# A change to a kernel

A Trainium2 kernel in Tile for eight cores. Each change is traced through the code before it is run; then its result is given, and at the end why.

## The kernel

This version passes the check below. Parts that the changes do not touch are left out, as marked.

~~~python
import functools
from contextlib import ExitStack
import ml_dtypes
import numpy as np
from concourse import bass, mybir
from concourse.libnrt import (
    PhysicalAddress,
    get_dma_mask_from_physical,
    logical_to_physical_core_id,
)
from concourse.kernels.custom_comms.operand import DstId, remote_transfer
from concourse.kernels.custom_comms.subchip_allgather import plan
AF = mybir.ActivationFunctionType
ALU = mybir.AluOpType
AX = mybir.AxisListType
# ... lines 16 to 18 left out
def input_shard_spec():
    batch = ("core_a", "core_b")
    chip = ("core_a", "core_b", "hbm")
# ... lines 22 to 31 left out
def _tables():
# ... lines 33 to 42 left out
    mask = np.where(k <= q, 0.0, -1e30).astype(np.float32)
# ... lines 44 to 46 left out
    return np.concatenate([perm, mask, np.cos(fr), np.sin(fr)], axis=1).astype(ml_dtypes.bfloat16)
def kernel(tc, ins, outs):
    nc = tc.nc
    out = outs[0]
    with ExitStack() as es:
        sb = es.enter_context(tc.sbuf_pool(name="sb", bufs=1))
# ... lines 53 to 61 stand in the diff
            return ps.tile(shape, dt, name=tag, tag=tag, bufs=bufs)
        def misc(shape, dt=F32):
            return PT(shape, dt, "misc", 2)
        v, a, g, t = nc.vector, nc.scalar, nc.gpsimd, nc.tensor
        wsum_all = S([16, 8, 2], F32, "wsum_all")
        w_all = S([128, 8, 2048], BF16, "w_all")
        ot_all = S([128, 2, 2, 256], BF16, "ot_all")
        g_all = S([128, 2, 2, 256], BF16, "g_all")
# ... lines 70 to 127 stand in the diff
        delta = S([128, 2, 512], F32, "delta")
        uown = S([128, 2, 512], BF16, "uown")
        negA = S([128, 2, 16], F32, "negA")
        duT = S([128, 2, 4, 128], BF16, "duT")
        cbc = S([128, 16, 512], BF16, "cbc")
        st6 = S([128, 4, 6], F32, "st6")
        mv = S([128, 4, 2], F32, "mv")
        wabs = S([128, 2], F32, "wabs")
        scr = S([128, 1024], BF16, "scr")
        vaug = S([128, 4, 8, 33], BF16, "vaug")
        wsum = S([16, 2], F32, "wsum")
# ... lines 139 to 145 stand in the diff
            v.tensor_scalar(ve[:, 0:n], src, scale, eps, ALU.mult, ALU.add)
            g.tensor_tensor(dst, ve[:, 0:n], phalf[:, 0:n], ALU.pow)
        xnT = S([128, 4, 512], BF16, "xnT")
        qk = S([128, 2, 2, 512], BF16, "qk")
# ... lines 150 to 157 stand in the diff
        thr = S([128, 2], F32, "thr")
        nthr = S([128, 2], F32, "nthr")
        w_mine = S([128, 2048], BF16, "w_mine")
        tern = S([128, 2, 2, 1024], BF16, "tern")
        cdr = dr.tile([16, 512], BF16, name="cdr")
        def pair_exchange(src, dst, part, sem):
            runs = len(src)
            for arm in tc.SwitchCoreId([E.Pool], n=NODE):
                me = plan(2, arm.node_id_4 & 1)[arm.pa.phys]
                tr = []
                for to, w in enumerate(me.writes):
                    pa = PhysicalAddress.from_phys(w.dst)
                    eng = [e_ for e_ in range(16) if w.engines >> e_ & 1]
                    per = len(eng) // runs
                    for q_ in range(runs):
                        tr.append(remote_transfer(
                            dst_ids=[DstId(rid=pa.rid, pnc=pa.pnc)],
                            dma_engine_mask=sum(1 << e_ for e_ in eng[q_ * per:(q_ + 1) * per]),
                            remote_sem=sem.sem,
                            src=src[q_][:, to * 256:(to + 1) * 256],
                            dst=part(me.rank, q_),
                        ))
                cc.remote_dma_fused(tr)
            cc.wait_inc(sem, 16, acquire=dst)
        cw = convw[:].rearrange("p t k -> p (t k)")
        def inproj(e):
            p = misc([128, 512])
            for d in range(2):
                t.matmul(p[:], inT[:, d, e * 128:(e + 1) * 128], ctxT[:, d, :], start=d == 0, stop=d == 1)
            v.tensor_copy(xin[:, e, 4:516], p[:])
        def conv(e):
            p2 = PT([128, 512], F32, "dbu", 2)
            for k in range(4):
                t.matmul(p2[:], dg[:, e * 4 + k, :], xin[:, e, 1 + k:513 + k], start=k == 0, stop=k == 3)
            a.activation(u[:, e, :], p2[:], AF.Silu, bias=convb32[:, e:e + 1])
        def xdbl(e):
            t.matmul(pd[:], xpT[:, e, :], u[:, e, :], start=e == 0, stop=e == 3)
        def bn(i):
            v.bn_stats(st6[:, i, :], x_t[:, i, :])
            v.bn_aggr(mv[:, i, :], st6[:, i, :])
        def xn_transpose(d):
            p = PT([128, 4, 128], BF16, "st", 3)
            for i in range(4):
                t.transpose(p[:, i, :], xn[:, i, d * 128:(d + 1) * 128], ident[:])
            a.copy(xnT[:, d, :], p[:])
# ... lines 203 to 209 stand in the diff
            cc.wait_inc(cc.sems[0], 16, acquire=[wsum_all[:]])
        def weight_scale():
            p = misc([128, 16])
            t.matmul(p[:], ones16[0:16, :], wsum_all[:].rearrange("p r f -> p (r f)"), start=True, stop=True)
            v.tensor_reduce(gam[:], p[:].rearrange("p (r f) -> p f r", f=2), AX.X, ALU.add)
            v.tensor_scalar(gam[:], gam[:], 1.0 / (16.0 * 1048576.0), None, ALU.mult)
            v.tensor_scalar(thr[:], gam[:], 1e-6, 0.5, ALU.add, ALU.mult)
            v.tensor_scalar(nthr[:], gam[:], 1e-6, -0.5, ALU.add, ALU.mult)
        def weight_signs(j, w):
            wf = w[:].rearrange("p t d -> p (t d)")
            v.tensor_scalar(tern[:, j, 0, :], wf, thr[:, j:j + 1], None, ALU.is_gt)
            v.tensor_scalar(tern[:, j, 1, :], wf, nthr[:, j:j + 1], -1.0, ALU.is_lt, ALU.mult)
        def weight_transpose(j, r):
            p = PT([128, 4, 128], F32, "st", 3)
            for c in range(4):
                if j == 0:
                    k, i = 2 * r + c // 2, c % 2
                    off = i * 512 + k * 128
                else:
# ... lines 229 to 235 stand in the diff
        units = [(0, 0), (1, 0), (0, 1), (1, 1)]
# ... lines 237 to 243 stand in the diff
            a.copy(raws[i][:], p[:])
        def qk_mul(i):
            rcs[i] = wk.tile([128, 2, 512], BF16, name="rc", tag="rc", bufs=2)
# ... lines 247 to 271 stand in the diff
                c0 += n_
            a.activation(e_[:], p[:], AF.Exp, scale=float(1.0 / np.sqrt(32.0)))
        def attend(hh):
            po = misc([128, 4, 2, 33])
            for m in range(2):
                for i in range(4):
                    for j in range(i + 1):
                        t.matmul(po[:, i, m, :], pt[hh, m, j][:, (i - j) * 128:(i - j + 1) * 128], vaug[:, j, m * 4 + hh, :],
                                 start=j == 0, stop=j == i)
            v.reciprocal(rec[:, hh, :, :], po[:, :, :, 32])
            v.tensor_tensor(on[:].rearrange("p i (m h c) -> p i m h c", m=2, h=4)[:, :, :, hh, :], po[:, :, :, 0:32],
                            rec[:, hh, :, :].unsqueeze(3).to_broadcast([128, 4, 2, 32]), ALU.mult)
        def o_transpose(m):
            p = misc([128, 4, 128], BF16)
            for i in range(4):
                t.transpose(p[:, i, :], on[:, i, m * 128:(m + 1) * 128], ident[:])
            a.copy(otT[:, m, :], p[:])
        def o_exchange():
            pair_exchange([otT[:, 0, :], otT[:, 1, :]], [ot_all[:]], lambda r, q_: ot_all[:, r, q_, :], cc.sems[2])
        x1, zn = {}, {}
        def x1_mm(i):
            p = PT([128, 512], F32, "st", 3)
            t.matmul(p[:], ident[:], xown[:, i, :], start=True, stop=False)
            for s_ in range(2):
                for m in range(2):
                    t.matmul(p[:], ot_all[:, s_, m, i * 128:(i + 1) * 128], wo[:, 2 * s_ + m, :],
                             start=False, stop=(s_ + m) == 2)
            x1[i] = p
        def z_stats(i):
            s6 = wk.tile([128, 6], F32, name="s6")
            m2 = wk.tile([128, 2], F32, name="m2")
            v.bn_stats(s6[:], x1[i][:])
            v.bn_aggr(m2[:], s6[:])
            rz = wk.tile([128, 1], F32, name="rz")
            rsqrt(rz[:], m2[:, 1:2], 1e-5)
            v.tensor_scalar(rz[:], rz[:], 0.5, None, ALU.mult)
            nz = wk.tile([128, 1], F32, name="nz")
            v.scalar_tensor_tensor(nz[:], m2[:, 0:1], -1.0, rz[:], ALU.mult, ALU.mult)
            zn[i] = rz, nz
        def z_silu(i):
            rz, nz = zn[i]
            zh = wk.tile([128, 512], BF16, name="zh", tag="w1", bufs=2)
            th = wk.tile([128, 512], BF16, name="th", tag="w2", bufs=2)
            a.activation(zh[:], x1[i][:], AF.Identity, bias=nz[:], scale=rz[:])
            a.activation(th[:], x1[i][:], AF.Tanh, bias=nz[:], scale=rz[:])
            v.scalar_tensor_tensor(szt[:, i, :], th[:], 1.0, zh[:], ALU.add, ALU.mult)
        def g_exchange(e):
            pair_exchange([gt[:, e, :]], [g_all[:, :, e, :]], lambda r, q_: g_all[:, r, e, :], cc.sems[3 + e])
# ... lines 320 to 338 left out
        def scan_out(k):
            e, n = divmod(k, 16)
            if n == 0:
                yps[e] = PT([128, 512], F32, "y", 1)
                t.matmul(yps[e][:], diagD[:, e, :], uown[:, e, :], start=True, stop=False)
            t.matmul(yps[e][:], ident[:], prs[k][:], start=False, stop=n == 15)
            if k == 15:
                v.tensor_copy(yd[:], yps[0][:])
        def build_dB(i, eng):
            b_ = bT[:, :, 2 * i:2 * i + 2].rearrange("p c n -> p n c").unsqueeze(3).to_broadcast([128, 2, 4, 128])
            if eng is g:
                g.affine_select(dB[:, 2 * i:2 * i + 2, :, :], b_, [[0, 2], [0, 4], [-1, 128]], ALU.is_equal, 0.0,
                                base=0, channel_multiplier=1)
            else:
                v.tensor_tensor(dB[:, 2 * i:2 * i + 2, :, :], ident[:].unsqueeze(1).unsqueeze(1).to_broadcast([128, 2, 4, 128]),
# ... lines 354 to 367 stand in the diff
            for src, dst in ((ctx_t, ctxT), (inw, inT)):
                for d in range(2):
                    p = misc([128, 512], BF16)
                    for l in range(4):
                        t.transpose(p[:, l * 128:(l + 1) * 128], src[:, l, d * 128:(d + 1) * 128], ident[:])
                    if d == 0:
                        v.tensor_copy(dst[:, d, :], p[:])
                    else:
                        a.copy(dst[:, d, :], p[:])
            for e in range(4):
                g.affine_select(dg[:, 4 * e:4 * e + 4, :], cw[:, 4 * e:4 * e + 4].unsqueeze(2).to_broadcast([128, 4, 128]),
                                [[0, 4], [-1, 128]], ALU.is_equal, 0.0, base=0, channel_multiplier=1)
            v.tensor_copy(convb32[:], convb[:])
            pd = PT([48, 512], F32, "y", 1)
# ... lines 382 to 453 stand in the diff
                    scan_decay(0)
# ... lines 455 to 489 stand in the diff
                scan(k, k in (1, 3, 5, 8, 31))
                if k < 30:
                    scan_decay(k + 2)
                if k >= 2:
                    scan_out(k - 2)
                for step in work.get(k, []):
                    step()
            scan_out(30)
            scan_out(31)
# ... lines 499 to 506 stand in the diff
                r, first = arm.logical % 8, phys(0)
                mask = [get_dma_mask_from_physical(phys(s), first) for s in range(8)]
# ... lines 509 to 626 stand in the diff
~~~

## The check

Each version is built for the chip and then run in the instruction-level simulator with its race detector on. The run must end, and the outputs must be finite and agree with the reference within bounds. A version can fail by a data race, a semaphore race, a deadlock, NaN or inf, wrong values, a read of memory that it has not written, or a refusal by the build. The simulator fills memory that was never written with NaN and refuses most reads of bytes that still belong to an earlier tile. Tile gives a tile its slot at its first write; tiles of one tag take their slots in the order in which the code first writes them, while other ready work may be reordered; a deadlock over slots is found when the kernel is built.

## Change 1, to the kernel above

~~~diff
--- before.py
+++ after.py
@@ -53,9 +53,9 @@
         wk = es.enter_context(tc.sbuf_pool(name="wk", bufs=3))
         ps = es.enter_context(tc.psum_pool(name="ps", bufs=2))
         dr = es.enter_context(tc.tile_pool(name="dr", bufs=1, space=bass.MemoryType.DRAM))
-        share = {"cbc": "sA", "clipped": "sA", "dB": "sB", "hT": "sB", "dg": "sD", "x2s": "sD", "xin": "sE",
+        share = {"cbc": "sA", "ffn": "sA", "dB": "sB", "hT": "sB", "dg": "sD", "qk": "sD", "xin": "sE",
                  "w_mine": "sE", "x_t": "sF", "tern": "sF", "ctx_t": "sG", "on": "sG", "inw": "sH", "otT": "sH",
-                 "ctxT": "sI", "csw": "sI", "inT": "sJ", "xhT": "sJ", "scr": "sK", "hx": "sK"}
+                 "inT": "sJ", "xhT": "sJ", "scr": "sK", "u": "sL", "sg": "sL", "qpad": "sM", "x2s": "sM"}
         def S(shape, dt, name):
             return sb.tile(shape, dt, name=name, tag=share.get(name, name))
         def PT(shape, dt, tag, bufs):
@@ -70,58 +70,67 @@
         o_all = dr.tile([2, 128, 8, 512], BF16, name="o_all")
         chip = [list(range(8))]
         cc = es.enter_context(tc.collective(
-            replica_groups=chip, shared_outs=[wsum_all[:], w_all[:], ot_all[:], g_all[:], o_all[:]], sems=7))
-        ctx_t = S([128, 4, 256], BF16, "ctx_t")
-        nc.sync.dma_start(out=ctx_t[:], in_=ins["ctx_1024"][0].rearrange("(t p) d -> p t d", p=128))
-        inw = S([128, 4, 256], BF16, "inw")
-        nc.scalar.dma_start(out=inw[:], in_=ins["L0_xattn_in_proj_w"][:, :].rearrange("(t p) d -> p t d", p=128))
-        convw = S([128, 4, 4], BF16, "convw")
-        nc.scalar.dma_start(out=convw[:], in_=ins["L0_xattn_conv_w"][:, :].rearrange("(t p) k -> p t k", p=128))
-        convb = S([128, 4], BF16, "convb")
-        nc.scalar.dma_start(out=convb[:], in_=ins["L0_xattn_conv_b"][:].rearrange("(t p) -> p t", p=128))
-        x_t = S([128, 4, 512], BF16, "x_t")
-        nc.sync.dma_start(out=x_t[:], in_=ins["x"][0].rearrange("(t p) d -> p t d", p=128))
-        xpw = S([48, 512], BF16, "xpw")
-        g.dma_start(out=xpw[:], in_=ins["L0_xattn_x_proj_w"][:, :])
-        dtw = S([128, 2, 17], BF16, "dtw")
-        g.dma_start(out=dtw[:, :, 0:16], in_=ins["L0_xattn_dt_proj_w"][:, :].rearrange("(t p) k -> p t k", p=128))
-        g.dma_start(out=dtw[:, :, 16:17], in_=ins["L0_xattn_dt_proj_b"][:].rearrange("(t p k) -> p t k", p=128, k=1))
-        alog = S([128, 2, 16], BF16, "alog")
-        g.dma_start(out=alog[:], in_=ins["L0_xattn_A_log"][:, :].rearrange("(t p) k -> p t k", p=128))
-        wfc = S([128, 2, 512], BF16, "wfc")
-        nc.sync.dma_start(out=wfc[:], in_=ins["L0_ffn_w_fc"][:, :].rearrange("(t p) d -> p t d", p=128))
-        wpj = S([128, 4, 256], BF16, "wpj")
-        nc.sync.dma_start(out=wpj[:], in_=ins["L0_ffn_w_proj"][:, :].rearrange("(t p) d -> p t d", p=128))
+            replica_groups=chip, shared_outs=[wsum_all[:], w_all[:], ot_all[:], g_all[:], o_all[:]], sems=8))
+        E = mybir.EngineType
+        ident = S([128, 128], BF16, "ident")
+        ones = S([128, 128], BF16, "ones")
+        qpad = S([128, 2, 4, 512], BF16, "qpad")
+        with tc.manual_schedule(engines={E.DVE, E.Pool}):
+            v.memset(ones[:], 1.0)
+            g.affine_select(ident[:], ones[:], [[-1, 128]], ALU.is_equal, 0.0, base=0, channel_multiplier=1)
+            g.memset(qpad[:].rearrange("p a b c -> p (a b c)").bitcast(F32), 0.0)
         pid = nc.partition_id()
         half = pid % 2
+        ctx_t = S([128, 4, 256], BF16, "ctx_t")
+        x_t = S([128, 4, 512], BF16, "x_t")
+        wfc = S([128, 2, 512], BF16, "wfc")
+        wpj = S([128, 4, 256], BF16, "wpj")
         wq = S([128, 4, 3, 256], BF16, "wq")
-        wqv = ins["L0_attn_w_qkv"][:, :].rearrange("(k p) (t c) -> p k t c", p=128, t=3)
-        for i in range(3):
-            nc.sync.dma_start(out=wq[:, :, i, :], in_=wqv[:, :, i, bass.ds(half * 256, 256)])
+        tb = S([128, 1280], BF16, "tb")
+        wo = S([128, 4, 512], BF16, "wo")
+        xown = S([128, 2, 512], BF16, "xown")
+        dvec = S([128, 2], BF16, "dvec")
+        inw = S([128, 4, 256], BF16, "inw")
+        convw = S([128, 4, 4], BF16, "convw")
+        convb = S([128, 4], BF16, "convb")
+        xpw = S([48, 512], BF16, "xpw")
+        dtw = S([128, 2, 16], BF16, "dtw")
+        dtb = S([128, 2], BF16, "dtb")
+        alog = S([128, 2, 16], BF16, "alog")
         tabs = nc.inline_tensor(_tables(), "rope_tables")
-        tb = S([128, 1280], BF16, "tb")
-        nc.sync.dma_start(out=tb[:], in_=tabs[:, :])
+        with tc.manual_schedule(engines={E.SP, E.Activation}):
+            ld, lda = nc.sync.dma_start, nc.scalar.dma_start
+            ld(out=ctx_t[:], in_=ins["ctx_1024"][0].rearrange("(t p) d -> p t d", p=128))
+            ld(out=x_t[:], in_=ins["x"][0].rearrange("(t p) d -> p t d", p=128))
+            ld(out=wfc[:], in_=ins["L0_ffn_w_fc"][:, :].rearrange("(t p) d -> p t d", p=128))
+            ld(out=wpj[:], in_=ins["L0_ffn_w_proj"][:, :].rearrange("(t p) d -> p t d", p=128))
+            wqv = ins["L0_attn_w_qkv"][:, :].rearrange("(k p) (t c) -> p k t c", p=128, t=3)
+            for i in range(3):
+                ld(out=wq[:, :, i, :], in_=wqv[:, :, i, bass.ds(half * 256, 256)])
+            ld(out=tb[:], in_=tabs[:, :])
+            ld(out=wo[:], in_=ins["L0_attn_w_o"][:, :].rearrange("(t p) d -> p t d", p=128))
+            ld(out=xown[:], in_=ins["x"][0].rearrange("(s t p) d -> p s t d", p=128, s=2)[:, bass.ds(half, 1), :, :].squeeze(1))
+            ld(out=dvec[:], in_=ins["L0_xattn_D"][:].rearrange("(t p) -> p t", p=128))
+            lda(out=inw[:], in_=ins["L0_xattn_in_proj_w"][:, :].rearrange("(t p) d -> p t d", p=128))
+            lda(out=convw[:], in_=ins["L0_xattn_conv_w"][:, :].rearrange("(t p) k -> p t k", p=128))
+            lda(out=xpw[:], in_=ins["L0_xattn_x_proj_w"][:, :])
+            lda(out=convb[:], in_=ins["L0_xattn_conv_b"][:].rearrange("(t p) -> p t", p=128))
+            lda(out=dtw[:], in_=ins["L0_xattn_dt_proj_w"][:, :].rearrange("(t p) k -> p t k", p=128))
+            lda(out=dtb[:], in_=ins["L0_xattn_dt_proj_b"][:].rearrange("(t p) -> p t", p=128))
+            lda(out=alog[:], in_=ins["L0_xattn_A_log"][:, :].rearrange("(t p) k -> p t k", p=128))
         perm, maskt, cs = tb[:, 0:128], tb[:, 128:256], tb[:, 256:1280].rearrange("p (s c) -> p s c", s=2)
-        wo = S([128, 4, 512], BF16, "wo")
-        nc.sync.dma_start(out=wo[:], in_=ins["L0_attn_w_o"][:, :].rearrange("(t p) d -> p t d", p=128))
-        xown = S([128, 2, 512], BF16, "xown")
-        nc.sync.dma_start(out=xown[:], in_=ins["x"][0].rearrange("(s t p) d -> p s t d", p=128, s=2)[:, bass.ds(half, 1), :, :].squeeze(1))
-        dvec = S([128, 2], BF16, "dvec")
-        nc.sync.dma_start(out=dvec[:], in_=ins["L0_xattn_D"][:].rearrange("(t p) -> p t", p=128))
-        ident = S([128, 128], BF16, "ident")
-        ones = S([128, 128], BF16, "ones")
         warm = S([128, 512], BF16, "warm")
         ones16 = S([128, 128], F32, "ones16")
         phalf = S([128, 4], F32, "phalf")
         xin = S([128, 4, 516], BF16, "xin")
-        dtl = S([17, 512], BF16, "dtl")
+        dtb32 = S([128, 2], F32, "dtb32")
         convb32 = S([128, 4], F32, "convb32")
         ctxT = S([128, 2, 512], BF16, "ctxT")
         inT = S([128, 2, 512], BF16, "inT")
         dg = S([128, 16, 128], BF16, "dg")
         u = S([128, 4, 512], BF16, "u")
         xpT = S([128, 4, 48], BF16, "xpT")
-        dtT = S([17, 2, 128], BF16, "dtT")
+        dtT = S([16, 2, 128], BF16, "dtT")
         csb = S([48, 512], BF16, "csb")
         bT = S([128, 4, 16], BF16, "bT")
         dB = S([128, 16, 4, 128], BF16, "dB")
@@ -139,7 +148,6 @@
         rs = S([128, 4], F32, "rs")
         nb = S([128, 4], F32, "nb")
         xn = S([128, 4, 512], BF16, "xn")
-        E = mybir.EngineType
         def rsqrt(dst, src, eps, scale=1.0):
             n = dst.shape[1]
             ve = wk.tile([128, 4], F32, name="ve")
@@ -150,8 +158,8 @@
         on = S([128, 4, 256], BF16, "on")
         rec = S([128, 4, 4, 2], F32, "rec")
         otT = S([128, 2, 512], BF16, "otT")
-        szt = S([128, 2, 512], BF16, "szt")
-        gt = S([128, 2, 512], BF16, "gt")
+        sg = S([128, 2, 2, 512], BF16, "sg")
+        szt, gt = sg[:, 0, :, :], sg[:, 1, :, :]
         yd = S([128, 512], BF16, "yd")
         diagD = S([128, 2, 128], BF16, "diagD")
         gam = S([128, 2], F32, "gam")
@@ -203,7 +211,7 @@
         def weight_abs(j, w):
             a.activation(scr[:], w[:].rearrange("p t d -> p (t d)"), AF.Abs, accum_out=wabs[:, j:j + 1])
         def weight_sums():
-            p = misc([16, 2])
+            p = PT([16, 2], F32, "st", 3)
             t.matmul(p[:], ones16[:, 0:16], wabs[:], start=True, stop=True)
             v.tensor_copy(wsum[:], p[:])
             cc.remote_dma_broadcast_einops(wsum_all[:], wsum[:], remote_sem=cc.sems[0], repeat="R p f -> S p R f")
@@ -229,7 +237,7 @@
                     off = c * 256 + r * 128
                 for s in range(2):
                     t.matmul(p[:, c, :], tern[:, j, s, off:off + 128], ident[:], start=s == 0, stop=s == 1)
-            a.copy(w_mine[:, j * 1024 + r * 512:j * 1024 + (r + 1) * 512], p[:].rearrange("p c h -> p (c h)"))
+            v.tensor_copy(w_mine[:, j * 1024 + r * 512:j * 1024 + (r + 1) * 512], p[:].rearrange("p c h -> p (c h)"))
         def weight_gather():
             cc.remote_dma_broadcast_einops(w_all[:], w_mine[:], remote_sem=cc.sems[1], repeat="R p f -> S p R f")
             cc.wait_inc(cc.sems[1], 16, acquire=[w_all[:]])
@@ -237,7 +245,7 @@
         raws, rcs = {}, {}
         def qk_mm(i):
             j, m = units[i]
-            p = misc([128, 512])
+            p = PT([128, 512], F32, "st", 3)
             for d in range(4):
                 t.matmul(p[:], wq[:, d, j, m * 128:(m + 1) * 128], xnT[:, d, :], start=d == 0, stop=d == 3)
             raws[i] = wk.tile([128, 512], BF16, name="raw", tag="w1", bufs=2)
@@ -247,25 +255,28 @@
             v.tensor_tensor(rcs[i][:], raws[i][:].unsqueeze(1).to_broadcast([128, 2, 512]), cs, ALU.mult)
         def qk_rot(i):
             j, m = units[i]
-            p = misc([128, 512])
+            p = PT([128, 512], F32, "st", 3)
             t.matmul(p[:], ident[:], rcs[i][:, 0, :], start=True, stop=False)
             t.matmul(p[:], perm, rcs[i][:, 1, :], start=False, stop=True)
             a.copy(qk[:, j, m, :], p[:])
+            if j == 0:
+                for hh in range(4):
+                    r_ = slice(32 * hh, 32 * hh + 32)
+                    nc.sync.dma_start(out=qpad[r_, m, hh, :], in_=qk[r_, 0, m, :])
         def v_proj(i):
             p = misc([128, 256])
             for d in range(4):
                 t.matmul(p[:], xnT[:, d, i * 128:(i + 1) * 128], wq[:, d, 2, :], start=d == 0, stop=d == 3)
             a.copy(vaug[:, i, :, 0:32], p[:].rearrange("p (h c) -> p h c", h=8))
-        groups = ([(0, 0)], [(1, 0)], [(0, 1), (0, 3)], [(1, 1), (1, 3)], [(0, 2), (1, 2)])
+        groups = ([(0, 0)], [(0, 1), (0, 3)], [(1, 0)], [(1, 1), (1, 3)], [(0, 2), (1, 2)])
         pt = {}
         def scores(hh, gi):
-            r_ = slice(32 * hh, 32 * hh + 32)
             p = PT([128, 512], F32, "st", 3)
-            e_ = wk.tile([128, 512], BF16, name="pt", bufs=10)
+            e_ = wk.tile([128, 512], BF16, name="pt", bufs=7)
             c0 = 0
             for m, j in groups[gi]:
                 n_ = 512 - 128 * j
-                t.matmul(p[:, c0:c0 + n_], qk[r_, 1, m, j * 128:(j + 1) * 128], qk[r_, 0, m, j * 128:512],
+                t.matmul(p[:, c0:c0 + n_], qk[:, 1, m, j * 128:(j + 1) * 128], qpad[:, m, hh, j * 128:512],
                          start=True, stop=False, skip_group_check=True)
                 t.matmul(p[:, c0:c0 + 128], ident[:], maskt, start=False, stop=True, skip_group_check=True)
                 pt[hh, m, j] = e_[:, c0:c0 + n_]
@@ -354,14 +365,11 @@
                                 b_, ALU.mult)
         with tc.manual_schedule(engines={E.PE, E.Activation, E.DVE, E.Pool}):
             v.memset(warm[:], 0.0)
-            v.memset(ones[:], 1.0)
             v.memset(ones16[:], 1.0)
             v.memset(phalf[:], -0.5)
-            g.affine_select(ident[:], ones[:], [[-1, 128]], ALU.is_equal, 0.0, base=0, channel_multiplier=1)
             a.preload_act_table(AF.Silu)
             v.memset(xin[:, :, 0:4], 0.0)
-            v.memset(dtl[:], 1.0)
-            v.memset(vaug[:], 1.0)
+            v.memset(vaug[:, :, :, 32:33], 1.0)
             p = PT([128, 512], F32, "st", 3)
             for i in range(8):
                 t.matmul(p[:], warm[:, 0:128], warm[:], start=True, stop=True)
@@ -382,72 +390,70 @@
             inproj(0)
             inproj(1)
             conv(0)
+            v.tensor_copy(dtb32[:], dtb[:])
+            bn(0)
             inproj(2)
             p = PT([128, 4, 48], BF16, "st", 3)
             for e in range(4):
                 t.transpose(p[:, e, :], xpw[:, e * 128:(e + 1) * 128], ident[0:48, 0:48])
+            p2 = PT([16, 2, 128], BF16, "st", 3)
+            for e in range(2):
+                t.transpose(p2[:, e, :], dtw[:, e, :], ident[:])
+            conv(1)
+            weight_abs(0, wfc)
+            bn(1)
+            inproj(3)
+            conv(2)
+            weight_abs(1, wpj)
+            bn(2)
+            conv(3)
             v.tensor_copy(xpT[:], p[:])
-            p = PT([17, 2, 128], BF16, "st", 3)
-            for e in range(2):
-                t.transpose(p[:, e, :], dtw[:, e, :], ident[:])
-            v.tensor_copy(dtT[:], p[:])
-            weight_abs(0, wfc)
-            conv(1)
-            inproj(3)
-            weight_abs(1, wpj)
-            bn(0)
-            bn(1)
-            conv(2)
-            weight_sums()
-            xdbl(0)
-            bn(2)
+            v.tensor_copy(dtT[:], p2[:])
             bn(3)
-            conv(3)
             rsqrt(rs[:], mv[:, :, 1], 1e-5)
-            v.scalar_tensor_tensor(nb[:], mv[:, :, 0], -1.0, rs[:], ALU.mult, ALU.mult)
-            xdbl(1)
+            for e in range(3):
+                xdbl(e)
             a.preload_act_table_set("natural_log_exp_and_others")
-            xdbl(2)
-            for i in range(2):
-                v.tensor_scalar(xn[:, i, :], x_t[:, i, :], rs[:, i:i + 1], nb[:, i:i + 1], ALU.mult, ALU.add)
             xdbl(3)
-            v.tensor_copy(dtl[0:16, :], pd[0:16, :])
-            a.copy(csb[32:48, :], pd[32:48, :])
+            v.tensor_copy(csb[:], pd[:])
             nc.sync.dma_start(out=cdr[:, :], in_=csb[32:48, :])
             for n0, n1 in ((0, 2), (2, 6), (6, 11), (11, 16)):
                 nc.sync.dma_start(out=cbc[:, n0:n1, :].rearrange("p n l -> p (n l)"),
                                   in_=cdr[n0:n1, :].rearrange("n l -> (n l)").partition_broadcast(128))
-            for i in range(2, 4):
+            v.scalar_tensor_tensor(nb[:], mv[:, :, 0], -1.0, rs[:], ALU.mult, ALU.mult)
+            for i in range(2):
                 v.tensor_scalar(xn[:, i, :], x_t[:, i, :], rs[:, i:i + 1], nb[:, i:i + 1], ALU.mult, ALU.add)
+            a.activation(negA[:], alog[:], AF.Exp)
             pdt = []
             for e in range(2):
                 p = misc([128, 512])
-                t.matmul(p[:], dtT[:, e, :], dtl[:], start=True, stop=True)
+                t.matmul(p[:], dtT[:, e, :], csb[0:16, :], start=True, stop=True)
                 pdt.append(p)
             p = PT([128, 4, 16], F32, "dbu", 2)
             for c in range(4):
                 for e in range(4):
                     t.matmul(p[:, c, :], u[:, e, c * 128:(c + 1) * 128], xpT[:, e, 16:32], start=e == 0, stop=e == 3)
             m40 = [wk.tile([128, 512], F32, name="m40", tag="f2", bufs=2) for _ in range(2)]
-            for e in range(2):
-                v.tensor_scalar(m40[e][:], pdt[e][:], 40.0, None, ALU.min)
+            v.tensor_scalar(m40[0][:], pdt[0][:], dtb32[:, 0:1], 40.0, ALU.add, ALU.min)
             v.tensor_copy(bT[:], p[:])
-            a.activation(negA[:], alog[:], AF.Exp)
+            v.tensor_scalar(m40[1][:], pdt[1][:], dtb32[:, 1:2], 40.0, ALU.add, ALU.min)
+            for i in range(2, 4):
+                v.tensor_scalar(xn[:, i, :], x_t[:, i, :], rs[:, i:i + 1], nb[:, i:i + 1], ALU.mult, ALU.add)
+            v.tensor_scalar(negA[:], negA[:], -1.0, None, ALU.mult)
             v.tensor_copy(uown[:], u[:, bass.ds(half * 2, 2), :])
-            v.tensor_scalar(negA[:], negA[:], -1.0, None, ALU.mult)
+            a.activation(m40[0][:], m40[0][:], AF.Exp)
+            a.activation(m40[0][:], m40[0][:], AF.Ln, bias=1.0)
+            a.activation(m40[1][:], m40[1][:], AF.Exp)
+            a.activation(m40[1][:], m40[1][:], AF.Ln, bias=1.0)
+            xn_transpose(0)
+            weight_sums()
             for i in range(4):
                 build_dB(i, g)
-            xn_transpose(0)
-            a.activation(m40[0][:], m40[0][:], AF.Exp)
-            a.activation(m40[0][:], m40[0][:], AF.Ln, bias=1.0)
-            xn_transpose(1)
-            a.activation(m40[1][:], m40[1][:], AF.Exp)
-            a.activation(m40[1][:], m40[1][:], AF.Ln, bias=1.0)
             for e in range(2):
-                v.tensor_tensor(delta[:, e, :], pdt[e][:], m40[e][:], ALU.max)
+                v.scalar_tensor_tensor(delta[:, e, :], pdt[e][:], dtb32[:, e:e + 1], m40[e][:], ALU.add, ALU.max)
                 du = wk.tile([128, 512], BF16, name="du", tag="w2", bufs=2)
                 v.tensor_tensor(du[:], delta[:, e, :], uown[:, e, :], ALU.mult)
-                p = PT([128, 4, 128], BF16, "st", 3)
+                p = misc([128, 4, 128], BF16)
                 for c in range(4):
                     t.transpose(p[:, c, :], du[:, c * 128:(c + 1) * 128], ident[:])
                 if e == 0:
@@ -455,35 +461,35 @@
                 a.copy(duT[:, e, :, :], p[:])
                 if e == 0:
                     scan_input(0)
+                    xn_transpose(1)
                     scan_decay(1)
+                    xn_transpose(2)
+            xn_transpose(3)
+            qk_mm(0)
             for i in range(4, 8):
                 build_dB(i, g)
             for e in range(2):
                 g.affine_select(diagD[:, e, :], dvec[:, e:e + 1].to_broadcast([128, 128]),
                                 [[-1, 128]], ALU.is_equal, 0.0, base=0, channel_multiplier=1)
-            work = {0: [lambda: xn_transpose(2), weight_scale],
-                    1: [lambda: xn_transpose(3), lambda: weight_signs(0, wfc)],
-                    2: [lambda: qk_mm(0), lambda: weight_signs(1, wpj)],
-                    3: [lambda: qk_mul(0), lambda: qk_mm(1)],
-                    4: [lambda: qk_rot(0), lambda: qk_mul(1), lambda: qk_mm(2)],
-                    5: [lambda: qk_rot(1), lambda: qk_mul(2), lambda: qk_mm(3)],
-                    6: [lambda: qk_rot(2), lambda: qk_mul(3), lambda: v_proj(0), lambda: v_proj(1)],
-                    7: [lambda: qk_rot(3), lambda: v_proj(2), lambda: v_proj(3)],
-                    8: [], 23: [lambda: attend(3)],
-                    24: [lambda: o_transpose(0), lambda: o_transpose(1), o_exchange],
-                    28: [lambda: x1_mm(0), lambda: z_stats(0), lambda: x1_mm(1), lambda: z_stats(1)],
-                    29: [lambda: z_silu(0), lambda: z_silu(1)],
+            work = {0: [lambda: qk_mul(0), lambda: qk_mm(1)],
+                    1: [lambda: qk_rot(0), lambda: qk_mul(1), lambda: qk_mm(2)],
+                    2: [lambda: qk_rot(1), lambda: qk_mul(2), lambda: qk_mm(3), weight_scale],
+                    3: [lambda: qk_rot(2), lambda: qk_mul(3), lambda: v_proj(0), lambda: weight_signs(0, wfc)],
+                    4: [lambda: qk_rot(3), lambda: v_proj(1), lambda: v_proj(2), lambda: v_proj(3), lambda: weight_signs(1, wpj)],
+                    10: [weight_gather],
+                    20: [lambda: attend(3), lambda: o_transpose(0), lambda: o_transpose(1)],
+                    22: [o_exchange, lambda: a.preload_act_table_set("exp_and_others")],
+                    26: [lambda: x1_mm(0), lambda: x1_mm(1), lambda: z_stats(0), lambda: z_stats(1)],
+                    28: [lambda: z_silu(0), lambda: z_silu(1)],
                     30: [gate0]}
             for hh in range(4):
                 for gi in range(5):
-                    at = 8 + (hh * 5 + gi) * 3 // 4
+                    at = 5 + (hh * 5 + gi) * 3 // 4
                     work.setdefault(at, []).append(lambda hh=hh, gi=gi: scores(hh, gi))
                     if gi == 1 and hh > 0:
                         work[at].append(lambda hh=hh: attend(hh - 1))
             for j in range(4):
-                work.setdefault(8 + 2 * j, []).append(lambda j=j: weight_transpose(j // 2, j % 2))
-            work.setdefault(15, []).append(weight_gather)
-            work.setdefault(26, []).append(lambda: a.preload_act_table_set("exp_and_others"))
+                work.setdefault(5 + j, []).append(lambda j=j: weight_transpose(j // 2, j % 2))
             for k in range(32):
                 if k < 31:
                     scan_input(k + 1)
@@ -499,8 +505,9 @@
             v.tensor_tensor(gt[:, 1, :], yps[1][:], szt[:, 1, :], ALU.mult)
             g_exchange(1)
             a.preload_act_table(AF.Gelu)
-        def to_rank0(i):
-            sem = cc.sems[5 + i]
+        ob = S([128, 2, 512], BF16, "ob")
+        def to_rank0(n, i, c0, c1):
+            sem = cc.sems[5 + n]
             for arm in tc.SwitchCoreId([E.Pool], n=2 * NODE):
                 def phys(r):
                     return logical_to_physical_core_id(arm.logical - arm.logical % 8 + r, arm.node_id_4, trn_type="TRN2")
@@ -509,118 +516,144 @@
                 pa = PhysicalAddress.from_phys(first)
                 cc.remote_dma_fused([remote_transfer(
                     dst_ids=[DstId(rid=pa.rid, pnc=pa.pnc)], dma_engine_mask=mask[r], remote_sem=sem.sem,
-                    src=ob[:, i, :], dst=o_all[i, :, r, :])])
+                    src=ob[:, i, c0:c1], dst=o_all[i, :, r, c0:c1])])
                 if r == 0:
-                    cc.wait_inc(sem, sum(bin(m_).count("1") for m_ in mask), acquire=[o_all[i, :, :, :]])
+                    cc.wait_inc(sem, sum(bin(m_).count("1") for m_ in mask), acquire=[o_all[i, :, :, c0:c1]])
             with tc.If(pid == 0):
-                nc.sync.dma_start(out=out[:, :, :].rearrange("b s d -> (b s) d").rearrange("(r t p) d -> t p r d", r=8, t=2, p=128)[i],
-                                  in_=o_all[i, :, :, :])
-        x2s = S([128, 2, 512], F32, "x2s")
+                nc.sync.dma_start(
+                    out=out[:, :, :].rearrange("b s d -> (b s) d").rearrange("(r t p) d -> t p r d", r=8, t=2, p=128)[i][:, :, c0:c1],
+                    in_=o_all[i, :, :, c0:c1])
         xhT = S([128, 4, 256], BF16, "xhT")
+        CLIP = (128.0 - 1e-6) / 128.0
         for i in range(2):
             p = x1[i]
-            for s in range(2):
-                for e in range(2):
-                    c = (2 * s + e) * 128
-                    t.matmul(p[:, c:c + 128], g_all[:, s, e, i * 128:(i + 1) * 128], ident[:],
+            for e in range(2):
+                for s_ in range(2):
+                    c = (2 * s_ + e) * 128
+                    t.matmul(p[:, c:c + 128], g_all[:, s_, e, i * 128:(i + 1) * 128], ident[:],
                              start=False, stop=True, skip_group_check=True)
-            s6 = wk.tile([128, 6], F32, name="s6")
-            m2 = wk.tile([128, 2], F32, name="m2")
-            v.bn_stats(s6[:], p[:])
+        hT = S([128, 2, 2048], BF16, "hT")
+        x2s = S([128, 2, 512], F32, "x2s")
+        ffn = S([128, 4, 2048], BF16, "ffn")
+        cen, cenT = ffn[:, 0:2, :], ffn[:, 2:4, :].rearrange("p i (k c) -> p i k c", k=16)
+        xf, xh, top, lim, xb, grams, mm, ex = {}, {}, {}, {}, {}, {}, {}, {}
+        def small(name, n=1):
+            return wk.tile([128, n], F32, name=name)
+        def x_stats(i):
+            s6, m2 = small("s6", 6), small("m2", 2)
+            v.bn_stats(s6[:], x1[i][:])
             v.bn_aggr(m2[:], s6[:])
-            rz = wk.tile([128, 1], F32, name="rz")
+            rz = small("rz")
             rsqrt(rz[:], m2[:, 1:2], 1e-11, 1.0 + 1e-6)
-            nz = wk.tile([128, 1], F32, name="nz")
+            xb[i] = m2, rz
+        def x_norm(i):
+            m2, rz = xb[i]
+            nz = small("nz")
             v.scalar_tensor_tensor(nz[:], m2[:, 0:1], -1.0, rz[:], ALU.mult, ALU.mult)
-            xf = wk.tile([128, 512], F32, name="xf", tag="f2", bufs=2)
-            a.activation(xf[:], p[:], AF.Identity, bias=nz[:], scale=rz[:])
-            a.copy(x2s[:, i, :], p[:])
-            hi = wk.tile([128, 1], F32, name="hi")
-            lo = wk.tile([128, 1], F32, name="lo")
-            v.tensor_reduce(hi[:], xf[:], AX.X, ALU.max, apply_absolute_value=True)
-            v.tensor_scalar(lo[:], hi[:], -(128.0 - 1e-6) / 128.0, None, ALU.mult)
-            v.tensor_scalar(hi[:], hi[:], (128.0 - 1e-6) / 128.0, None, ALU.mult)
-            xh = wk.tile([128, 512], BF16, name="xh", tag="w1", bufs=2)
-            v.tensor_scalar(xh[:], xf[:], hi[:], lo[:], ALU.min, ALU.max)
+            xf[i] = wk.tile([128, 512], BF16, name="xf", tag="w2", bufs=2)
+            a.activation(xf[i][:], x1[i][:], AF.Identity, bias=nz[:], scale=rz[:])
+        def x_absmax(i):
+            top[i] = small("top")
+            v.tensor_reduce(top[i][:], xf[i][:], AX.X, ALU.max, apply_absolute_value=True)
+        def x_clip(i):
+            hi, lo = small("hi"), small("lo")
+            v.tensor_scalar(hi[:], top[i][:], CLIP, None, ALU.mult)
+            v.tensor_scalar(lo[:], top[i][:], -CLIP, None, ALU.mult)
+            xh[i] = wk.tile([128, 512], BF16, name="xh", tag="w1", bufs=2)
+            v.tensor_scalar(xh[i][:], xf[i][:], hi[:], lo[:], ALU.min, ALU.max)
+        def x_transpose(i):
             p = misc([128, 4, 128], BF16)
             for d in range(4):
-                t.transpose(p[:, d, :], xh[:, d * 128:(d + 1) * 128], ident[:])
-            v.tensor_copy(xhT[:, :, i * 128:(i + 1) * 128], p[:])
-        csw = S([128, 512], F32, "csw")
-        p = PT([128, 512], F32, "st", 3)
-        for k in range(16):
-            t.matmul(p[:], ones[:], w_all[:, k // 2, 1024 + (k % 2) * 512:1536 + (k % 2) * 512], start=k == 0, stop=k == 15)
-        a.copy(csw[:], p[:])
-        hT = S([128, 16, 2, 132], BF16, "hT")
-        g.memset(hT[:, :, :, 128:129], 1.0)
-        hx = S([128, 2, 2, 2, 128], BF16, "hx")
-        for q_ in range(8):
-            p = PT([128, 2, 256], F32, "dbu", 2)
-            for i in range(2):
-                for d in range(4):
-                    t.matmul(p[:, i, :], w_all[:, q_, d * 256 + i * 128:d * 256 + (i + 1) * 128], xhT[:, d, :],
-                             start=d == 0, stop=d == 3)
-            hv = hT[:, 2 * q_:2 * q_ + 2, :, 0:128]
-            a.activation(hv, p[:].rearrange("p i (t c) -> p i t c", t=2), AF.Gelu, scale=gam[:, 0:1])
+                t.transpose(p[:, d, :], xh[i][:, d * 128:(d + 1) * 128], ident[:])
+            a.copy(xhT[:, :, i * 128:(i + 1) * 128], p[:])
+            a.copy(x2s[:, i, :], x1[i][:])
+        def ffn1(i, q_):
+            if q_ == 0:
+                mm[i] = small("hsum", 4), small("hsq", 4)
+                ex[i] = wk.tile([128, 2, 512], BF16, name="ex", bufs=2)
+            p = PT([128, 512], F32, "dbu", 2)
+            for d in range(4):
+                t.matmul(p[:], xhT[:, d, i * 128:(i + 1) * 128], w_all[:, 2 * q_:2 * q_ + 2, d * 256:(d + 1) * 256],
+                         start=d == 0, stop=d == 3)
+            hv = hT[:, i, q_ * 512:(q_ + 1) * 512]
+            a.activation(hv, p[:], AF.Gelu, scale=gam[:, 0:1], accum_out=mm[i][0][:, q_:q_ + 1])
+            junk = wk.tile([128, 512], BF16, name="junk", bufs=1)
+            a.activation(junk[:], hv, AF.Square, accum_out=mm[i][1][:, q_:q_ + 1])
             for mi, op in enumerate((ALU.max, ALU.min)):
-                if q_ == 1:
-                    v.tensor_tensor(hx[:, mi, :, :, :], hT[:, 0:2, :, 0:128], hv, op)
-                elif q_ > 1:
-                    v.tensor_tensor(hx[:, mi, :, :, :], hx[:, mi, :, :, :], hv, op)
-        hm = S([128, 2, 2, 128], BF16, "hm")
-        for mi, op in enumerate((ALU.max, ALU.min)):
-            v.tensor_tensor(hm[:, mi, :, :], hx[:, mi, 0, :, :], hx[:, mi, 1, :, :], op)
-        ob = S([128, 2, 512], BF16, "ob")
-        clipped = S([128, 16, 2, 128], BF16, "clipped")
-        for i in range(2):
-            pg = misc([128, 129])
-            for k in range(16):
-                t.matmul(pg[:], hT[:, k, i, 0:128], hT[:, k, i, 0:129], start=k == 0, stop=k == 15)
-            mean = wk.tile([128, 1], F32, name="mean")
-            v.tensor_scalar(mean[:], pg[:, 128:129], 1.0 / 2048, None, ALU.mult)
-            ss = wk.tile([128, 1], F32, name="ss")
-            junk = wk.tile([128, 128], F32, name="junk", bufs=2)
-            v.tensor_tensor_reduce(junk[:], pg[:, 0:128], ident[:], 1.0, 0.0, ALU.mult, ALU.add, ss[:])
-            msq = wk.tile([128, 1], F32, name="msq")
-            v.tensor_tensor(msq[:], mean[:], mean[:], ALU.mult)
-            var = wk.tile([128, 1], F32, name="var")
+                if q_ > 0:
+                    v.tensor_tensor(ex[i][:, mi, :], hT[:, i, 0:512] if q_ == 1 else ex[i][:, mi, :], hv, op)
+        def h_stats(i):
+            fo = wk.tile([128, 2, 256], BF16, name="fo", bufs=1)
+            m, e2 = small("mean"), small("e2", 2)
+            v.tensor_reduce(m[:], mm[i][0][:], AX.X, ALU.add)
+            for mi, op in enumerate((ALU.max, ALU.min)):
+                v.tensor_tensor(fo[:, mi, :], ex[i][:, mi, 0:256], ex[i][:, mi, 256:512], op)
+            v.tensor_scalar(m[:], m[:], 1.0 / 2048, None, ALU.mult)
+            for mi, op in enumerate((ALU.max, ALU.min)):
+                v.tensor_reduce(e2[:, mi:mi + 1], fo[:, mi, :], AX.X, op)
+            b1, g1, hi, lo = small("b1"), small("g1"), small("hi"), small("lo")
+            v.tensor_scalar(b1[:], e2[:, 1:2], -1.0, m[:], ALU.mult, ALU.add)
+            v.scalar_tensor_tensor(g1[:], e2[:, 0:1], m[:], b1[:], ALU.subtract, ALU.max)
+            v.tensor_scalar(hi[:], g1[:], CLIP, None, ALU.mult)
+            v.tensor_scalar(lo[:], g1[:], -CLIP, None, ALU.mult)
+            lim[i] = m, hi, lo
+        def h_clip(i, q_):
+            m, hi, lo = lim[i]
+            c = cen[:, i, q_ * 512:(q_ + 1) * 512]
+            v.tensor_scalar(c, hT[:, i, q_ * 512:(q_ + 1) * 512], m[:], hi[:], ALU.subtract, ALU.min)
+            v.tensor_scalar(c, c, lo[:], None, ALU.max)
+        scales = {}
+        def h_scale(i):
+            m = lim[i][0]
+            ss, msq, var, rh = small("ss"), small("msq"), small("var"), small("rh")
+            v.tensor_reduce(ss[:], mm[i][1][:], AX.X, ALU.add)
+            v.tensor_tensor(msq[:], m[:], m[:], ALU.mult)
             v.scalar_tensor_tensor(var[:], ss[:], 1.0 / 2048, msq[:], ALU.mult, ALU.subtract)
-            rh = wk.tile([128, 1], F32, name="rh")
             rsqrt(rh[:], var[:], 1e-6)
             v.tensor_tensor(rh[:], rh[:], gam[:, 1:2], ALU.mult)
-            nm = wk.tile([128, 1], F32, name="nm")
-            v.tensor_scalar(nm[:], mean[:], -1.0, None, ALU.mult)
-            pm = misc([128, 2, 128], BF16)
-            for mi in range(2):
-                t.transpose(pm[:, mi, :], hm[:, mi, i, :], ident[:])
-            mm = wk.tile([128, 2], F32, name="mm")
-            v.tensor_reduce(mm[:, 0:1], pm[:, 0, :], AX.X, ALU.max)
-            v.tensor_reduce(mm[:, 1:2], pm[:, 1, :], AX.X, ALU.min)
-            d1 = wk.tile([128, 2], F32, name="d1")
-            v.tensor_scalar(d1[:], mm[:], mean[:], None, ALU.subtract)
-            gm = wk.tile([128, 1], F32, name="gm")
-            v.scalar_tensor_tensor(gm[:], d1[:, 1:2], -1.0, d1[:, 0:1], ALU.mult, ALU.max)
-            v.tensor_scalar(gm[:], gm[:], (128.0 - 1e-6) / 128.0, None, ALU.mult)
-            hl = wk.tile([128, 2], F32, name="hl")
-            v.tensor_tensor(hl[:, 0:1], mean[:], gm[:], ALU.add)
-            v.tensor_tensor(hl[:, 1:2], mean[:], gm[:], ALU.subtract)
-            hb = wk.tile([128, 2, 128], BF16, name="hb", bufs=2)
-            v.tensor_copy(hb[:], hl[:].unsqueeze(2).to_broadcast([128, 2, 128]))
-            pbk = misc([128, 2, 128])
-            for mi in range(2):
-                t.matmul(pbk[:, mi, :], hb[:, mi, :], ident[:], start=True, stop=True)
-            bb = wk.tile([128, 2, 128], BF16, name="bb", bufs=2)
-            v.tensor_copy(bb[:], pbk[:])
-            po = PT([128, 512], F32, "st", 3)
-            for c in range(4):
-                cl = clipped[:, 4 * c:4 * c + 4, i, :]
-                v.tensor_tensor(cl, hT[:, 4 * c:4 * c + 4, i, 0:128],
-                                bb[:, 0, :].unsqueeze(1).to_broadcast([128, 4, 128]), ALU.min)
-                v.tensor_tensor(cl, cl, bb[:, 1, :].unsqueeze(1).to_broadcast([128, 4, 128]), ALU.max)
-                for k in range(4 * c, 4 * c + 4):
-                    t.matmul(po[:], clipped[:, k, i, :], w_all[:, k // 2, 1024 + (k % 2) * 512:1536 + (k % 2) * 512],
-                             start=k == 0, stop=k == 15)
-            o1 = wk.tile([128, 512], F32, name="o1", tag="f2", bufs=2)
-            v.scalar_tensor_tensor(o1[:], csw[:], nm[:], po[:], ALU.mult, ALU.add)
-            v.scalar_tensor_tensor(ob[:, i, :], o1[:], rh[:], x2s[:, i, :], ALU.mult, ALU.add)
-            to_rank0(i)
+            scales[i] = rh
+        def h_transpose(i, q_):
+            p = misc([128, 4, 128], BF16)
+            for b in range(4):
+                t.transpose(p[:, b, :], cen[:, i, q_ * 512 + b * 128:q_ * 512 + (b + 1) * 128], ident[:])
+            a.copy(cenT[:, i, 4 * q_:4 * q_ + 4, :], p[:])
+        def ffn2(i, n, c0, c1):
+            po = PT([128, 512], F32, "y", 1) if n % 2 else PT([128, 512], F32, "st", 3)
+            for k in range(16):
+                o_ = 1024 + (k % 2) * 512
+                t.matmul(po[:, c0:c1], cenT[:, i, k, :], w_all[:, k // 2, o_ + c0:o_ + c1], start=k == 0, stop=k == 15)
+            return po
+        def ffn_out(po, i, n, c0, c1):
+            v.scalar_tensor_tensor(ob[:, i, c0:c1], po[:, c0:c1], scales[i][:], x2s[:, i, c0:c1], ALU.mult, ALU.add)
+            to_rank0(n, i, c0, c1)
+        with tc.manual_schedule(engines={E.PE, E.Activation, E.DVE}):
+            x_stats(0)
+            x_stats(1)
+            x_norm(0)
+            x_norm(1)
+            x_absmax(0)
+            x_clip(0)
+            x_absmax(1)
+            x_clip(1)
+            x_transpose(0)
+            x_transpose(1)
+            for q_ in range(4):
+                ffn1(0, q_)
+            h_stats(0)
+            for q_ in range(4):
+                h_clip(0, q_)
+            for q_ in range(4):
+                ffn1(1, q_)
+            h_scale(0)
+            for q_ in range(4):
+                h_transpose(0, q_)
+            po = ffn2(0, 0, 0, 512)
+            h_stats(1)
+            for q_ in range(4):
+                h_clip(1, q_)
+                h_transpose(1, q_)
+            h_scale(1)
+            ffn_out(po, 0, 0, 0, 512)
+            for n, c0 in ((1, 0), (2, 256)):
+                po = ffn2(1, n, c0, c0 + 256)
+                ffn_out(po, 1, n, c0, c0 + 256)
~~~

### Trace

**Step 1. The diff, in order.**
- `share`: `ffn` joins `cbc` (sA), `qk` joins `dg` (sD), `sg` joins `u` (sL), `x2s` joins `qpad` (sM). `ctxT` and `scr` stand alone.
- `sems=7` becomes 8. `ident`, `ones` and the zeroed `qpad` come first, then the loads in an SP/Activation manual schedule.
- `dtl`'s ones row is replaced by `dtb32`. `dtw` loses its 17th column and `dtT` its 17th row.
- `szt` and `gt` become slices of `sg`.
- `weight_sums`, `qk_mm` and `qk_rot` use PSUM tag "st". `weight_transpose` evacuates on Vector.
- `qk_rot` copies q rows to `qpad` by DMA. `scores` contracts all 128 partitions. `pt` goes from 10 to 7 slots.
- The prologue and the `work` table are reordered. The `du` transposes move to "misc".
- `to_rank0(n, i, c0, c1)` uses `sems[5 + n]`.
- The FFN is rewritten token-major, in a manual schedule for PE, Activation and DVE.

**Step 2. Shared SBUF tags.** Each has one slot, so the second tile's first write must follow the first tile's last use.
- sD: `dg` is last read in `conv(3)`. `qk` is first written by `a.copy(qk[:, j, m, :], p[:])` at trip 1. Both take 4096 bytes.
- sL: `u` is last read by the `bT` matmuls and the `uown` copy. `sg` is first written in `z_silu` at trip 28. `scan_out` uses `uown`, not `u`.
- sM: `qpad` (8192 bytes) is last read by `scores(3, 4)`. `x2s` is written in `x_transpose`.
- sA and sB: `cbc` and `dB` serve the scan; `ffn` (16384 bytes) and `hT` (8192) are written after it.
- sE and sF: `w_mine` starts at trip 5, after `conv(3)`; `tern` starts at trip 3, after the last `xn` line reads `x_t`.

No engine meets the second tile before the first tile's last reader, so no cycle appears. Some scan helpers are left out and are not guessed at.

**Step 3. SBUF space.** Growth is `qpad` 8 KiB, `ex` 4 and `junk` plus `fo` 2. Savings are `pt` 3, `qk` 4, `szt` and `gt` 4, plus `dtl`, `hb`, `bb`, `hm` and the old `junk`. The net is near zero or lower; the full total cannot be formed from the printed lines.

**Step 4. Could `scores` read NaN or the wrong head?** `g.memset(qpad[:].rearrange("p a b c -> p (a b c)").bitcast(F32), 0.0)` covers 4096 bf16 as 2048 words. For j == 0 units (0 and 2), rows `r_` land in `qpad[r_, m, hh, :]`, for m = 0 and 1. For hh = 2, partitions 64–95 hold q and the others hold zero, so multiplying by all 128 rows of `qk[:, 1, m, ...]` yields only head 2. The memset, DMA and matmul all name `qpad`, so Tile orders them. `qk_rot(3)` is at trip 4 and the first score at trip 5.

**Step 5. Are seven `pt` slots enough?** Before `attend(0)` the tiles are five for head 0 plus (1,0) and (1,1): seven. `attend(hh - 1)` is appended right after `scores(hh, 1)`, so (1,2) waits only on an earlier `attend(0)`. Middle: two remain, then three and two more make seven before `attend(1)`. Last: n = 19 gives trip 5 + 57 // 4 = 19, and `attend(3)` is at 20. The count is exact and does not block.

**Step 6. PSUM slots.** 2 + 3 + 2 + 1 gives eight banks.
- "misc": `pdt` holds both. For e = 0 the `du` transpose needs slot 0, which the `delta` line for e = 0 frees before `du` exists. For e = 1 likewise. `weight_sums` and `xn_transpose` use "st" in between, so they do not queue behind `pdt`.
- "st": `xpT`'s and `dtT`'s sources hold two until their DVE copies. No printed PE instruction before those copies needs two further slots. `x1[0]` and `x1[1]` hold two from trip 26; scores end at 19, and `ffn2(0, ...)` has the third.
- "y": `pd`, `yps[0]`, `yps[1]`, then `ffn2` with n = 1, after the `gt` product has read `yps[1]`.

**Step 7. Accumulation bits.** `x1_mm` opens with `start=True`, and later g_all matmuls use `start=False` in the same bank. The Trainium skill's PSUM page says that a matmul without the first flag adds where the bit is set, and that Vector and Scalar accesses leave the bits alone. No other start touches a held x1 bank, so the addition holds. In `ffn2` one group at a time fills a bank.

**Step 8. Delta arithmetic.** `csb` has all 48 rows of `pd`; `csb[0:16, :]` and `dtT` both start at partition 0. `m40` is min(p + b, 40), then Exp and Ln with bias 1. `delta` is max(p + b, m40). This equals the earlier bias row. `vaug` columns 0–31 come from `v_proj`, and column 32 from the memset.

**Step 9. Loads moved off Pool.** Could `xpw`, `dtw` or `alog` have needed a cast, which the skill's DMA page reserves for GpSimd? Their dtype is not printed. The sibling weights `L0_xattn_conv_w` and `L0_xattn_D` already reach bf16 tiles through scalar and sync, so no printed line indicates a cast.

**Step 10. FFN layout.** In `ffn1`, `w_all[:, 2 * q_:2 * q_ + 2, d * 256:(d + 1) * 256]` yields 512 columns; for q_ = 3 the shards are 6 and 7, hidden 1536–2047, stored at `hT[:, i, 1536:2048]`. A two-level moving pattern against a flat 512 output has equal counts and fits one bank. `cenT` tile k = 4q + b pairs with shard k // 2, half k % 2, for k = 0 and 15 alike.

**Step 11. FFN statistics.** `accum_out` fills all four columns of `hsum` and `hsq`. `ex` is first written at q_ = 1 from `hT[:, i, 0:512]`, never read unwritten. g1 is max(max − mean, mean − min), and clipping hT − mean equals the earlier clip followed by the `csw` correction. `var` uses ss/2048 − mean². `rh` includes `gam[:, 1:2]`. `hi` and `lo` have four allocations over three slots; the fourth follows `x_clip(0)`.

**Step 12. FFN order.** DVE runs `h_scale(1)` before `ffn_out(po, 0, ...)`. Its Pool power precedes the first `to_rank0`, whose source `ob` DVE writes later, so Pool cannot be stuck in that wait first. PE transposes use "misc", emptied by Activation.

**Step 13. Semaphores.** n = 0, 1, 2 take 5, 6, 7; exchanges take 0–4. That is eight, one use each. Slices `c0:c1` are disjoint, and `acquire` names the same range that the output DMA reads. `tc.If` now sits inside a manual schedule; `SwitchCoreId` already did.

**Step 14. Weight chain.** Sums precede `weight_scale` at trip 2, signs are at 3 and 4, transposes at 5–8, the gather at 10. Every core sends before it waits.

**Step 15. Weighing.** No certain fault was found. The riskiest new access is the full-height read of `qpad`, closed by the whole-tile memset; the remaining doubts are `tc.If` in a manual schedule and the mixed-rank matmul. A pass is the forecast.

Verdict before the run: it passes the check (chance of passing: 75 in 100).

### Result

The version passed the check.

## Why change 1 passed

A near version deadlocked:

~~~text
concourse.bass_interp.DeadlockException: Deadlock detected!
Tile misc_362 (needed by I-363, InstMatmult from kernel.py::213) is waiting for a slot of tag 'misc' (without tag= or offset=, a tile's tag is its name) of pool 'ps' (bufs=2); all of that tag's slots are held by misc_333, misc_335.
If the tiles on a line above must be live at the same time, raise bufs= for their tag or give some of them another tag.
Core 0, ins I-364, InstTensorCopy from kernel.py::214 deadlocked waiting for instruction I-363, InstMatmult from kernel.py::213 to complete in instruction I-364
[cut]
~~~

From that version to this one (the hunks that bear on the fault; 6 others are left out):

~~~diff
--- before.py
+++ after.py
@@ -210,5 +212,5 @@
             a.activation(scr[:], w[:].rearrange("p t d -> p (t d)"), AF.Abs, accum_out=wabs[:, j:j + 1])
         def weight_sums():
-            p = misc([16, 2])
+            p = PT([16, 2], F32, "st", 3)
             t.matmul(p[:], ones16[:, 0:16], wabs[:], start=True, stop=True)
             v.tensor_copy(wsum[:], p[:])
@@ -433,20 +435,19 @@
                     t.matmul(p[:, c, :], u[:, e, c * 128:(c + 1) * 128], xpT[:, e, 16:32], start=e == 0, stop=e == 3)
             m40 = [wk.tile([128, 512], F32, name="m40", tag="f2", bufs=2) for _ in range(2)]
-            for e in range(2):
-                v.tensor_scalar(m40[e][:], pdt[e][:], dtb32[:, e:e + 1], 40.0, ALU.add, ALU.min)
+            v.tensor_scalar(m40[0][:], pdt[0][:], dtb32[:, 0:1], 40.0, ALU.add, ALU.min)
             v.tensor_copy(bT[:], p[:])
-            a.activation(negA[:], alog[:], AF.Exp)
+            v.tensor_scalar(m40[1][:], pdt[1][:], dtb32[:, 1:2], 40.0, ALU.add, ALU.min)
+            for i in range(2, 4):
+                v.tensor_scalar(xn[:, i, :], x_t[:, i, :], rs[:, i:i + 1], nb[:, i:i + 1], ALU.mult, ALU.add)
+            v.tensor_scalar(negA[:], negA[:], -1.0, None, ALU.mult)
             v.tensor_copy(uown[:], u[:, bass.ds(half * 2, 2), :])
-            v.tensor_scalar(negA[:], negA[:], -1.0, None, ALU.mult)
-            weight_sums()
-            for i in range(4):
-                build_dB(i, g)
-            xn_transpose(0)
             a.activation(m40[0][:], m40[0][:], AF.Exp)
             a.activation(m40[0][:], m40[0][:], AF.Ln, bias=1.0)
             a.activation(m40[1][:], m40[1][:], AF.Exp)
             a.activation(m40[1][:], m40[1][:], AF.Ln, bias=1.0)
-            xn_transpose(1)
-            xn_transpose(2)
+            xn_transpose(0)
+            weight_sums()
+            for i in range(4):
+                build_dB(i, g)
             for e in range(2):
                 v.scalar_tensor_tensor(delta[:, e, :], pdt[e][:], dtb32[:, e:e + 1], m40[e][:], ALU.add, ALU.max)
~~~

The easiest place to break is `weight_sums()` in its new position. It runs after `pdt.append(p)` has filled both "misc" slots and before the `delta` lines, which are the last reads of `pdt`. In the passing version its tile is `p = PT([16, 2], F32, "st", 3)`. At that call `xn_transpose(0)` has one "st" tile, and the `xpT` and `dtT` sources were copied out earlier. A slot is therefore available without any "misc" release.

The near version wrote `p = misc([16, 2])` and likewise called `weight_sums()` between the `pdt` matmuls and `delta`. Its message says misc_362, needed by matmul I-363, waits while misc_333 and misc_335 hold all slots. Counted back from misc_362 over the printed lines, these numbers fall on the two `pdt` tiles, each followed by its one matmul. I-364, an InstTensorCopy, waits for I-363; by the hunk's line numbers, line 213 is the matmul of `weight_sums` and line 214 is `v.tensor_copy(wsum[:], p[:])`. The `delta` reads that would free a slot stand behind that copy on DVE, whose order the manual schedule fixes.

The rule, from the code and the message: a tile cannot wait for a slot whose last reader is queued behind that tile's own reader. The old kernel also used "misc", but called `weight_sums()` after `conv(2)`, before `pdt` existed.

On a chip. No chip run of this version is shown, and a pass in the simulator leaves that open.

The trace in hindsight. The forecast was right. Step 6 decided it: both `pdt` tiles hold "misc", while `weight_sums` and `xn_transpose` use "st", so they do not queue behind `pdt`. That is the cycle the near version shows. Recounted and correct: eight banks, seven `pt` tiles before `attend(0)`, last score at trip 19, 2048 words in the memset, eight semaphores. Step 15 named the `qpad` read as riskiest, whereas the near run points to the tag in step 6. The pass settles for the checker the open doubts over `tc.If` inside the manual schedule, the mixed-rank `ffn1` matmul, and the load dtypes of step 9. Step 2 left the unprinted scan helpers open, and step 3 could not form the full space total.

To carry over. When a helper that takes a PSUM tile is moved in a manually ordered schedule, count the tag's tiles live at the new position, and check that the last reader of one of them does not stand behind the helper's own evacuation on the same engine.
